# A change to a kernel

A Trainium2 kernel in raw Bass for eight cores. Each change is traced through the code before it is run; then its result is given, and at the end why.

## The inputs

From the reference program:

~~~python
kernel_name = 'mk_seq_preln_d1_jaxref_1024_5deb16'
def setup_inputs(seed: int = 0):
    np.random.seed(seed)
    _w = jnp.asarray
    def _L0_attn_setup():
        import jax, jax.numpy as jnp
        import numpy as np
        HEAD_SIZE = 64
        key = jax.random.key(seed)
        ks = jax.random.split(key, 5)
        B, N, D, H, E, O = (2, 2048, 1024, 16, HEAD_SIZE, 1024)
        return {'query': jax.random.normal(ks[0], (B, N, D), dtype=jnp.float32), 'Wq': jax.random.normal(ks[1], (H, D, E), dtype=jnp.float32) / np.sqrt(D), 'Wk': jax.random.normal(ks[2], (H, D, E), dtype=jnp.float32) / np.sqrt(D), 'Wv': jax.random.normal(ks[3], (H, D, E), dtype=jnp.float32) / np.sqrt(D), 'Wp': jax.random.normal(ks[4], (H * E, O), dtype=jnp.float32) / np.sqrt(H * E), 'bp': jnp.zeros((O,), dtype=jnp.float32)}
    _L0_attn_in = _L0_attn_setup()
    def _L0_ffn_setup():
        import jax, jax.numpy as jnp
        import numpy as np
        THRESHOLD = 0.1
        key = jax.random.key(seed)
        k1, k2, k3 = jax.random.split(key, 3)
        B, S, D, E = (4, 4096, 1024, 8)
        inputs = jax.random.normal(k1, (B, S, D), dtype=jnp.float32)
        gate_w = jax.random.normal(k2, (D, E), dtype=jnp.float32) * 0.02
        gate_b = jnp.zeros((E,), dtype=jnp.float32)
        expert_w = jax.random.normal(k3, (E, D, D), dtype=jnp.float32) * 0.02
        expert_b = jnp.zeros((E, D), dtype=jnp.float32)
        return {'inputs': inputs, 'gate_w': gate_w, 'gate_b': gate_b, 'expert_w': expert_w, 'expert_b': expert_b}
    _L0_ffn_in = _L0_ffn_setup()
    _d = {
        "L0_attn_query": _L0_attn_in["query"],
        "L0_attn_Wq": _L0_attn_in["Wq"],
        "L0_attn_Wk": _L0_attn_in["Wk"],
        "L0_attn_Wv": _L0_attn_in["Wv"],
        "L0_attn_Wp": _L0_attn_in["Wp"],
        "L0_attn_bp": _L0_attn_in["bp"],
        "L0_ffn_gate_w": _L0_ffn_in["gate_w"],
        "L0_ffn_gate_b": _L0_ffn_in["gate_b"],
        "L0_ffn_expert_w": _L0_ffn_in["expert_w"],
        "L0_ffn_expert_b": _L0_ffn_in["expert_b"],
    }
    _x0 = _d["L0_attn_query"]
    _d["L0_attn_query"] = jax.random.normal(jax.random.fold_in(jax.random.key(seed), 1), (4, 4096, 1024), dtype=_x0.dtype)
    del _x0
    return _d
~~~

## The kernel

This version passes the check below. Parts that the changes do not touch are left out, as marked.

~~~python
import numpy as np
from contextlib import ExitStack
import concourse.bass as bass
import concourse.mybir as mybir
from concourse.bass_utils import run_bass_kernel_spmd
F32 = mybir.dt.float32
BF16 = mybir.dt.bfloat16
AF = mybir.ActivationFunctionType
ALU = mybir.AluOpType
AX = mybir.AxisListType.X
CFG_FULL = dict(D=1024, H=16, NSEQ=4096, QH=2048, NE=8)
def build_program(cfg):
    D, H, NSEQ, QH, NE = (cfg[k] for k in ("D", "H", "NSEQ", "QH", "NE"))
    DC = D // 128
    NP = H // 2
    NT = QH // 128
    TB = 512
    NTB = NSEQ // TB
    NQB = QH // TB
    NCH = NSEQ // 128
    NB = NP * NQB
    NS = NB * NCH
    NTASK = NE * 2
    NOST = 4
    NEST = 4
    nc = bass.Bass(trn_type="TRN2", target_bir_lowering=False)
    def dram_in(name, shape):
        return nc.dram_tensor(name, shape, F32, kind="ExternalInput").ap()
# ... lines 29 to 33 left out
    bp = dram_in("bp", [1, D])
# ... lines 35 to 37 left out
    be = dram_in("be", [NE, D])
    idn = dram_in("idn", [128, 128])
    sel = dram_in("sel", [128, 128])
    y = nc.dram_tensor("y", [QH, D], F32, kind="ExternalOutput").ap()
    Kd = nc.dram_tensor("Kd", [NP, 128, 2, NSEQ], BF16, kind="Internal").ap()
    Qd = nc.dram_tensor("Qd", [NP, 128, 2, QH], BF16, kind="Internal").ap()
    Vd = nc.dram_tensor("Vd", [NP, 128, NCH, 256], BF16, kind="Internal").ap()
    es = ExitStack()
    with es:
        def sb(name, shape, dt=F32):
            return es.enter_context(nc.sbuf_tensor(name, shape, dt))
        ident = sb("ident", [128, 128])
# ... lines 50 to 56 left out
        gwh = sb("gwh", [128, DC * NE], BF16)
        gwl = sb("gwl", [128, DC * NE], BF16)
        gbr = sb("gbr", [128, NE])
        s_all = sb("s_all", [128, NT * NE])
        gsc = sb("gsc", [128, 6 * NE + 8])
        sTb = sb("sTb", [8, 128])
        base = (nc.sbuf_base + 63) // 64 * 64
        K1 = 1024
        def at(name, off, shape, dt=F32):
            return nc.alloc_sbuf_tensor_at(name, shape, dt, offset=base + off)
# ... lines 67 to 75 left out
        oh = at("oh", 104 * K1, [128, NP * QH], BF16)
        ol = at("ol", 136 * K1, [128, NP * QH], BF16)
        wph = at("wph", 168 * K1, [128, DC * D], BF16)
        wpl = at("wpl", 184 * K1, [128, DC * D], BF16)
# ... lines 80 to 89 left out
        wst = [at("wst%d" % i, 184 * K1 + 4 * K1 * i, [128, D]) for i in range(2)]
        ost = [at("ost%d" % i, 192 * K1 + 2 * K1 * i, [128, 2 * TB], BF16) for i in range(NOST)]
        acc = at("acc", 0, [128, NT * D])
        bpr = at("bpr", 64 * K1, [128, D])
        weh = [at("weh0", 70 * K1, [128, DC * TB], BF16), at("weh1", 168 * K1, [128, DC * TB], BF16)]
        wel = [at("wel0", 78 * K1, [128, DC * TB], BF16), at("wel1", 176 * K1, [128, DC * TB], BF16)]
        est = [at("est%d" % i, 86 * K1 + 2 * K1 * i, [128, TB]) for i in range(NEST)]
        ln2 = at("ln2", 94 * K1, [128, D])
        besb = at("besb", 98 * K1, [NE, D])
        xh2 = at("xh2", 104 * K1, [128, DC * QH], BF16)
        xl2 = at("xl2", 136 * K1, [128, DC * QH], BF16)
        def psum(on, name, w):
            return on.enter_context(nc.psum_tensor(name, [128, w], F32))
# ... lines 103 to 114 left out
            psP = [psum(e1, "psP%d" % i, 1024) for i in range(2)]
        def sm(name):
            return es.enter_context(nc.semaphore(name))
        tTr, tG, tS, tP, tB, tPj, tX, tGm, tSt, tBe, tY = (
            sm(n) for n in ("tTr", "tG", "tS", "tP", "tB", "tPj", "tX", "tGm", "tSt", "tBe", "tY"))
        aRs, aHi, aW, aG, aE, aD, aO, aWp, aGe, aSc, aEw = (
            sm(n) for n in ("aRs", "aHi", "aW", "aG", "aE", "aD", "aO", "aWp", "aGe", "aSc", "aEw"))
        vIn, vSt, vLn, vLo, vW, vG, vP, vR, vN, vO, vWp = (
            sm(n) for n in ("vIn", "vSt", "vLn", "vLo", "vW", "vG", "vP", "vR", "vN", "vO", "vWp"))
        vX, vZ, vNm, vS, vBe, vEw, vY = (sm(n) for n in ("vX", "vZ", "vNm", "vS", "vBe", "vEw", "vY"))
        dC, dP0, dP7, dBp, dBe, dO = (sm(n) for n in ("dC", "dP0", "dP7", "dBp", "dBe", "dO"))
        dX = [sm("dX%d" % i) for i in range(2)]
        dW = [sm("dW%d" % i) for i in range(2)]
# ... lines 128 to 134 left out
        def gens(tb):
            out = [("k", p) for p in range(NP)]
            if tb < NQB:
                out += [("q", p) for p in range(NP)]
            return out + [("v", (h, t)) for h in range(2) for t in range(4)]
        def first_gen(tb):
            return 24 * min(tb, NQB) + 16 * max(tb - NQB, 0)
        NG = first_gen(NTB)
        NLN = NSEQ // 128
        def side(tb, j):
            return (4 * (tb + 1) + j // 4, j % 4) if tb + 1 < NTB and j < 16 else (None, None)
        def weight_chunk(tb, j):
            return 8 + j if tb == 0 and j < 16 else None
        WSRC = [wk] * 8 + [wq] * 8 + [wv] * 8
        WHI = [wkh] * 8 + [wqh] * 8 + [wvh] * 8
        WLO = [wkl] * 8 + [wql] * 8 + [wvl] * 8
        def wcols(q):
            c = q % 8
            return slice(c * D, (c + 1) * D)
        def xt_half(buf, L, h):
            return bass.AP(buf[(L // 4) % 2], h * 4 * TB + (L % 4) * 128, [[DC * TB, 128], [TB, 4], [1, 128]])
        def x2_half(buf, t, h):
            return bass.AP(buf, h * 4 * QH + t * 128, [[DC * QH, 128], [QH, 4], [1, 128]])
        def out_parts(g, kind):
            o = ost[g % NOST]
            if kind == "v":
                return tuple(bass.AP(o, z * 128, [[2 * TB, 128], [256, 4], [1, 128]]) for z in range(2))
            return o[:, 0:TB], o[:, TB:2 * TB]
        def ph(b, s):
            return pb[b][:, s * 1024 + 1:(s + 1) * 1024:2]
        def steps_after(B):
            return (B + 1) * NCH
        DRIP = 8
        DW_ = TB // DRIP
        def sync_prog(e):
            def x_tile(L):
                if L >= 2:
                    e.wait_ge(vLn, L - 1)
                e.dma_start(xst[L % 2][:, :], xin[L * 128:(L + 1) * 128, :]).then_inc(dX[L % 2], 16)
            def w_chunk(q):
                c = q % 8
                if q >= 2:
                    e.wait_ge(vW, q - 1)
                e.dma_start(wst[q % 2][:, :], WSRC[q][c * 128:(c + 1) * 128, :]).then_inc(dW[q % 2], 16)
            x_tile(0)
            w_chunk(0)
            e.dma_start(ident[:, :], idn[:, :]).then_inc(dC, 16)
            x_tile(1)
            w_chunk(1)
            e.dma_start(selm[:, :], sel[:, :]).then_inc(dC, 16)
            e.dma_start(gstg[:, :].rearrange("p (c g) -> p c g", c=DC),
                        gw[:, :].rearrange("(c dp) g -> dp c g", dp=128)).then_inc(dC, 16)
            e.dma_start(gbr[:, :], gb[:, :].broadcast_to([128, NE])).then_inc(dC, 16)
            x_tile(2)
            w_chunk(2)
            w_chunk(3)
            x_tile(3)
            for q in range(4, 8):
                w_chunk(q)
            def first_pair(tb, sem):
                e.dma_start(kb[0][:, :].rearrange("p (z n) -> p z n", z=2)[:, :, tb * TB:(tb + 1) * TB],
                            Kd[0, :, :, tb * TB:(tb + 1) * TB]).then_inc(sem, 16)
                e.dma_start(vb[0][:, tb * 1024:(tb + 1) * 1024].rearrange("p (c f) -> p c f", c=4),
                            Vd[0, :, tb * 4:(tb + 1) * 4, :]).then_inc(sem, 16)
            def stored(g):
                for s in range(NOST):
                    n = (g - s) // NOST + 1
                    if n > 0:
                        e.wait_ge(dS[s], 16 * n)
# ... lines 204 to 226 left out
            def q_block(B):
                p, qb = divmod(B, NQB)
                b = B % 3
                if B >= 3:
                    e.wait_ge(tS, (B - 2) * NCH)
                e.dma_start(qb_[b][:, :].rearrange("p (z n) -> p z n", z=2),
                            Qd[p, :, :, qb * TB:(qb + 1) * TB]).then_inc(dQ[b], 16)
            stored(first_gen(NQB) - 1)
            q_block(0)
            q_block(1)
            stored(NG - 5)
            first_pair(NTB - 1, dP7)
            stored(NG - 1)
            nwp = 0
            for B in range(NB):
                p, qb = divmod(B, NQB)
                if qb == 0 and p + 1 < NP:
                    if p == 0:
                        e.wait_ge(tG, NG)
                    else:
                        e.wait_ge(tP, NQB * NCH * p)
                    e.dma_start(kb[(p + 1) % 2][:, :].rearrange("p (z n) -> p z n", z=2),
                                Kd[p + 1, :, :, :]).then_inc(dKV[(p + 1) % 2], 16)
# ... lines 250 to 259 left out
            def res_tile(t):
                e.dma_start(acc[:, t * D:(t + 1) * D], xin[t * 128:(t + 1) * 128, :]).then_inc(dR[t // 8], 16)
            e.wait_ge(tP, NQB * NCH * (NP - 1))
            for t in range(8):
                res_tile(t)
            e.wait_ge(tS, NS)
            e.dma_start(bpr[:, :], bp[:, :].broadcast_to([128, D])).then_inc(dBp, 16)
            e.wait_ge(tP, NS)
            for t in range(8, NT):
                res_tile(t)
            def expert_chunk(ti, c):
                ei, h = divmod(ti, 2)
                n = ti * DC + c
                if n >= NEST:
                    e.wait_ge(vEw, n - NEST + 1)
                e.dma_start(est[n % NEST][:, :], we[ei, c * 128:(c + 1) * 128, h * TB:(h + 1) * TB]).then_inc(dE[n % NEST], 16)
            for c in range(NEST):
                expert_chunk(0, c)
            e.wait_ge(vO, NB)
            e.dma_start(besb[:, :], be[:, :]).then_inc(dBe, 16)
            for c in range(NEST, DC):
                expert_chunk(0, c)
            for ti in range(1, NTASK):
                for c in range(DC):
                    expert_chunk(ti, c)
                    if ti == NTASK - 1:
# ... lines 286 to 291 left out
        def y_tile(e, ti, t):
            h = ti % 2
            e.wait_ge(vY, ti * NT + t + 1)
            e.dma_start(y[t * 128:(t + 1) * 128, h * TB:(h + 1) * TB],
                        acc[:, t * D + h * TB:t * D + (h + 1) * TB]).then_inc(dO, 16)
        def tensor_prog(e):
            def mm3(out, lh, ll, rh, rl, start, stop):
                e.matmul(out, lh, rh, start=start, stop=False)
                e.matmul(out, lh, rl, start=False, stop=False)
                return e.matmul(out, ll, rh, start=False, stop=stop)
# ... lines 302 to 390 left out
            def spread(B):
                e.wait_ge(aD, B + 1)
                if B >= 1:
                    e.wait_ge(vR, DRIP * B)
                e.matmul(psB[:, :], selm[:, :], den[:, :], start=True, stop=True).then_inc(tB, 1)
            def attend(k):
                for n in (2 * k, 2 * k + 1):
                    values(n)
                for n in (2 * k, 2 * k + 1):
                    sums(n)
# ... lines 401 to 412 left out
            def project_out(t):
                ps = psP[t % 2]
                if t >= 2:
                    e.wait_ge(vX, t - 1)
                else:
                    e.wait_ge(aE, NS)
                if t == 0:
                    e.wait_ge(vWp, 16)
                if t % 4 == 0:
                    e.wait_ge(vO, NB - NQB + t // 4 + 1)
                for p in range(NP):
                    os = slice(p * QH + t * 128, p * QH + (t + 1) * 128)
                    for h in range(2):
                        ws = slice(p * D + h * TB, p * D + (h + 1) * TB)
                        r = mm3(ps[:, h * TB:(h + 1) * TB], oh[:, os], ol[:, os], wph[:, ws], wpl[:, ws],
                                p == 0, p == NP - 1)
                r.then_inc(tPj, 1)
            def transposes2(t):
                L = NLN + t
                e.wait_ge(vLn, L + 1)
                if t >= 1:
                    e.wait_ge(vLo, 2 * L)
                else:
                    e.wait_ge(vN, NB)
                for h in range(2):
                    for j in range(4):
                        c = h * 4 + j
                        r = e.transpose(psX[:, c * 128:(c + 1) * 128], ln2[:, c * 128:(c + 1) * 128], ident[:, :])
                    r.then_inc(tTr, 1)
            def gate(t):
                e.wait_ge(vLo, 2 * (NLN + t + 1))
                if t >= 1:
                    e.wait_ge(vZ, t)
                if t >= 2:
                    e.wait_ge(aSc, t - 1)
                else:
                    e.wait_ge(aD, NB)
                for c in range(DC):
                    xs = slice(c * QH + t * 128, c * QH + (t + 1) * 128)
                    r = mm3(psM[:, 0:NE], xh2[:, xs], xl2[:, xs], gwh[:, c * NE:(c + 1) * NE],
                            gwl[:, c * NE:(c + 1) * NE], c == 0, c == DC - 1)
                r.then_inc(tGm, 1)
            def gates_turned(t):
                e.wait_ge(vS, t + 1)
                e.wait_ge(vZ, min(t + 2, NT))
                e.transpose(psM[0:NE, 128:256], s_all[:, t * NE:(t + 1) * NE], ident[:, :]).then_inc(tSt, 1)
            def expert_bias(t, h):
                if h == 0:
                    e.wait_ge(aSc, t + 1)
                    e.wait_ge(dBe, 16)
                if 2 * t + h > 0:
                    e.wait_ge(vBe, 2 * t + h)
                else:
                    e.wait_ge(vR, DRIP * NB)
                e.matmul(psE[:, :], sTb[0:NE, :], besb[0:NE, h * TB:(h + 1) * TB],
                         start=True, stop=True).then_inc(tBe, 1)
            def expert_tile(ti, t):
                sl = ti % 2
                n = ti * NT + t
                out = psP[(n // 2) % 2][:, (n % 2) * 512:(n % 2 + 1) * 512]
                if n >= 4:
                    e.wait_ge(vY, n - 3)
                else:
                    e.wait_ge(vX, NT)
                if t == 0:
                    e.wait_ge(vEw, DC * (ti + 1))
                if ti == 0:
                    e.wait_ge(vLo, 2 * (NLN + t + 1))
                for c in range(DC):
                    xs = slice(c * QH + t * 128, c * QH + (t + 1) * 128)
                    ws = slice(c * TB, (c + 1) * TB)
                    r = mm3(out, xh2[:, xs], xl2[:, xs], weh[sl][:, ws], wel[sl][:, ws], c == 0, c == DC - 1)
                r.then_inc(tY, 1)
            for i in range(NT + 4):
                if i < NT:
                    project_out(i)
                else:
                    expert_tile(0, i - NT)
                if 4 <= i:
                    gates_turned(i - 4)
                    expert_bias(i - 4, 0)
                if 1 <= i <= NT:
                    transposes2(i - 1)
                if 4 <= i:
                    expert_bias(i - 4, 1)
                if 2 <= i <= NT + 1:
                    gate(i - 2)
            for n in range(4, NTASK * NT):
                expert_tile(n // NT, n % NT)
        def scalar_prog(a):
            def root(L):
                a.wait_ge(vSt, L + 1)
                a.activation(stats[:, 3:4], stats[:, 2:3], AF.Sqrt).then_inc(aRs, 1)
            def upper(L):
                for h in range(2):
                    a.wait_ge(tTr, 2 * L + h + 1)
                    a.copy(xt_half(xth, L, h), psT[L % 2][:, h * 512:(h + 1) * 512]).then_inc(aHi, 1)
            def weight(q):
                a.wait_ge(dW[q % 2], 16 * (q // 2 + 1))
                a.copy(WHI[q][:, wcols(q)], wst[q % 2][:, :]).then_inc(aW, 1)
            for q in range(2):
                weight(q)
# ... lines 515 to 518 left out
                    weight(q)
            a.wait_ge(dC, 64)
            a.copy(gwh[:, :], gstg[:, :]).then_inc(aW, 1)
            for tb in range(NTB):
                for j, (kind, k) in enumerate(gens(tb)):
                    g = first_gen(tb) + j
                    q = weight_chunk(tb, j)
                    if q is not None:
                        weight(q)
                    hi, _ = out_parts(g, kind)
                    a.wait_ge(tG, g + 1)
                    if g >= NOST:
                        a.wait_ge(dS[g % NOST], 16 * (g // NOST))
                    src = psG[g % 4][:, :]
                    if kind == "v":
                        src = src.rearrange("t (p f) -> t p f", p=4)
                    a.copy(hi, src).then_inc(aG, 1)
                    L, phase = side(tb, j)
                    if phase == 0:
# ... lines 538 to 542 left out
            def expo(n):
                a.wait_ge(tS, n + 1)
                if n >= 4:
                    a.wait_ge(tP, n - 3)
                a.activation(pb[n % 4].bitcast(F32)[:, :], psS[n % 2][:, :], AF.Exp,
                             bias=negs[:, 0:1], scale=0.125).then_inc(aE, 1)
            def take_sums(B):
                a.wait_ge(tP, steps_after(B))
                if B >= 1:
                    a.wait_ge(tB, B)
                a.copy(den[:, :], psD[:, :]).then_inc(aD, 1)
            def out_upper(B):
                p, qb = divmod(B, NQB)
                a.wait_ge(vN, B + 1)
                a.copy(oh[:, p * QH + qb * TB:p * QH + (qb + 1) * TB], onr[:, :]).then_inc(aO, 1)
            def proj_weight(i):
                c, h = divmod(i, 2)
                a.wait_ge(dWp[i % 2], 16 * (i // 2 + 1))
                a.copy(wph[:, c * D + h * TB:c * D + (h + 1) * TB], wpst[i % 2][:, :]).then_inc(aWp, 1)
# ... lines 562 to 574 left out
            def upper2(t):
                for h in range(2):
                    a.wait_ge(tTr, 2 * (NLN + t) + h + 1)
                    if h == 0:
                        a.wait_ge(tPj, t + 1)
                    a.copy(x2_half(xh2, t, h), psX[:, h * 512:(h + 1) * 512]).then_inc(aHi, 1)
            def gate_exp(t):
                a.wait_ge(vNm, t + 1)
                a.activation(gsc[:, NE:2 * NE], gsc[:, 0:NE], AF.Exp,
                             bias=gsc[:, 6 * NE:6 * NE + 1], scale=1.0).then_inc(aGe, 1)
            def gates_out(t):
                a.wait_ge(tSt, t + 1)
                if t >= 1:
                    a.wait_ge(tBe, 2 * t)
                a.copy(sTb[0:NE, :], psM[0:NE, 128:256]).then_inc(aSc, 1)
            def expert_weight(ti, c):
                n = ti * DC + c
                sl = ti % 2
                a.wait_ge(dE[n % NEST], 16 * (n // NEST + 1))
                if c == 0:
                    if ti == 0:
                        a.wait_ge(tP, NS)
                    elif ti == 1:
                        a.wait_ge(tPj, NT)
                    else:
                        a.wait_ge(tY, NT * (ti - 1))
                a.copy(weh[sl][:, c * TB:(c + 1) * TB], est[n % NEST][:, :]).then_inc(aEw, 1)
            for i in range(NT + 4):
                if i < NT:
                    root(NLN + i)
                if 4 <= i:
                    gates_out(i - 4)
                if 1 <= i <= NT:
                    upper2(i - 1)
                if 2 <= i <= NT + 1:
                    gate_exp(i - 2)
                if i < DC:
                    expert_weight(0, i)
            for ti in range(1, NTASK):
                for c in range(DC):
                    expert_weight(ti, c)
        def vector_prog(v):
            def statistics(L, x):
                for h in range(2):
                    v.bn_stats(bst[:, 6 * h:6 * h + 6], x[:, h * 512:(h + 1) * 512])
                v.drain()
                v.bn_aggr(stats[:, 0:2], bst[:, :])
                v.drain()
                v.tensor_add(stats[:, 4:5], stats[:, 1:2], eps[:, :])
                v.drain()
                v.reciprocal(stats[:, 2:3], stats[:, 4:5]).then_inc(vSt, 1)
            def normalize(L, x, out):
                v.wait_ge(aRs, L + 1)
                v.scalar_tensor_tensor(stats[:, 5:6], stats[:, 0:1], -1.0, stats[:, 3:4], ALU.mult, ALU.mult)
                v.drain()
                v.tensor_scalar(out, x, stats[:, 3:4], stats[:, 5:6], ALU.mult, ALU.add).then_inc(vLn, 1)
            def stats_x(L):
                v.wait_ge(dX[L % 2], 16 * (L // 2 + 1))
                v.drain()
                statistics(L, xst[L % 2][:, :])
            def norm_x(L):
                if L >= 2:
                    v.wait_ge(tTr, 2 * (L - 1))
                normalize(L, xst[L % 2][:, :], lnx[L % 2][:, :])
            def lower(L):
                for h in range(2):
                    v.wait_ge(aHi, 2 * L + h + 1)
                    v.tensor_tensor(xt_half(xtl, L, h), psT[L % 2][:, h * 512:(h + 1) * 512],
                                    xt_half(xth, L, h), ALU.subtract).then_inc(vLo, 1)
            def weight(q):
                v.wait_ge(aW, q + 1 if q < 8 else q + 2)
                v.tensor_tensor(WLO[q][:, wcols(q)], wst[q % 2][:, :], WHI[q][:, wcols(q)],
                                ALU.subtract).then_inc(vW, 1)
            v.memset(eps[:, :], 1e-5)
            v.memset(negs[:, :], -16.0)
            v.memset(ones[:, :], 1.0).then_inc(vIn, 1)
            for q in range(2):
                weight(q)
            for L in range(4):
# ... lines 654 to 656 left out
                for q in (2 + 2 * L, 3 + 2 * L) if L < 3 else ():
                    weight(q)
            v.wait_ge(aW, 9)
            v.tensor_tensor(gwl[:, :], gstg[:, :], gwh[:, :], ALU.subtract)
            for tb in range(NTB):
                for j, (kind, k) in enumerate(gens(tb)):
                    g = first_gen(tb) + j
                    q = weight_chunk(tb, j)
# ... lines 665 to 668 left out
                    if kind == "v":
                        src = src.rearrange("t (p f) -> t p f", p=4)
                    v.wait_ge(aG, g + 1)
                    v.tensor_tensor(lo, src, hi, ALU.subtract).then_inc(vG, 1)
                    L, phase = side(tb, j)
                    if phase == 0:
# ... lines 675 to 679 left out
            def split(n):
                b = n % 4
                v.wait_ge(aE, n + 1)
                v.tensor_tensor(pl[b][:, :], pb[b].bitcast(F32)[:, :], pb[b][:, 1:2048:2],
                                ALU.subtract).then_inc(vP, 1)
            def invert(B, i):
                if i == 0:
                    v.wait_ge(tB, B + 1)
                v.reciprocal(rec[:, i * DW_:(i + 1) * DW_], psB[:, i * DW_:(i + 1) * DW_]).then_inc(vR, 1)
            def scale_out(B):
                v.drain()
                if B >= 1:
                    v.wait_ge(aO, B)
                v.tensor_tensor(onr[:, :], psO[B % 2][:, :], rec[:, :], ALU.mult).then_inc(vN, 1)
            def out_lower(B):
                p, qb = divmod(B, NQB)
                os = slice(p * QH + qb * TB, p * QH + (qb + 1) * TB)
                v.wait_ge(aO, B + 1)
                v.tensor_tensor(ol[:, os], onr[:, :], oh[:, os], ALU.subtract).then_inc(vO, 1)
            def proj_weight(i):
                c, h = divmod(i, 2)
                ws = slice(c * D + h * TB, c * D + (h + 1) * TB)
                v.wait_ge(aWp, i + 1)
                v.tensor_tensor(wpl[:, ws], wpst[i % 2][:, :], wph[:, ws], ALU.subtract).then_inc(vWp, 1)
            for n in range(NS):
                B, c = divmod(n, NCH)
# ... lines 706 to 716 left out
                invert(NB - 1, i)
            scale_out(NB - 1)
            out_lower(NB - 1)
            def add_bias(t):
                if t == 0:
                    v.wait_ge(dBp, 16)
                if t % 8 == 0:
                    v.wait_ge(dR[t // 8], 16 * 8)
                o = acc[:, t * D:(t + 1) * D]
                v.tensor_tensor(o, o, bpr[:, :], ALU.add)
            def add_proj(t):
                o = acc[:, t * D:(t + 1) * D]
                v.wait_ge(tPj, t + 1)
                v.drain()
                v.tensor_tensor(o, o, psP[t % 2][:, :], ALU.add).then_inc(vX, 1)
            def lower2(t):
                for h in range(2):
                    v.wait_ge(aHi, 2 * (NLN + t) + h + 1)
                    v.tensor_tensor(x2_half(xl2, t, h), psX[:, h * 512:(h + 1) * 512], x2_half(xh2, t, h),
                                    ALU.subtract).then_inc(vLo, 1)
            Z, E_, G_, K_, W_, S_ = 0, NE, 2 * NE, 3 * NE, 4 * NE, 6 * NE
            def gate_max(t):
                v.wait_ge(tGm, t + 1)
                v.tensor_add(gsc[:, Z:Z + NE], psM[:, 0:NE], gbr[:, :]).then_inc(vZ, 1)
                v.drain()
                v.reduce_max(gsc[:, S_:S_ + 1], gsc[:, Z:Z + NE], axis=AX, negate=True).then_inc(vNm, 1)
            def gate_weights(t):
                v.wait_ge(aGe, t + 1)
                v.reduce_sum(gsc[:, S_ + 1:S_ + 2], gsc[:, E_:E_ + NE], axis=AX)
                v.drain()
                v.reciprocal(gsc[:, S_ + 2:S_ + 3], gsc[:, S_ + 1:S_ + 2])
                v.drain()
                v.tensor_scalar(gsc[:, G_:G_ + NE], gsc[:, E_:E_ + NE], gsc[:, S_ + 2:S_ + 3], None, ALU.mult)
                v.drain()
                v.tensor_single_scalar(gsc[:, K_:K_ + NE], gsc[:, G_:G_ + NE], 0.1, ALU.is_ge)
                v.drain()
                v.tensor_mul(gsc[:, W_:W_ + NE], gsc[:, G_:G_ + NE], gsc[:, K_:K_ + NE])
                v.drain()
                v.reduce_sum(gsc[:, S_ + 3:S_ + 4], gsc[:, W_:W_ + NE], axis=AX)
                v.drain()
                v.reciprocal(gsc[:, S_ + 4:S_ + 5], gsc[:, S_ + 3:S_ + 4])
                v.drain()
                v.tensor_scalar(s_all[:, t * NE:(t + 1) * NE], gsc[:, W_:W_ + NE],
                                gsc[:, S_ + 4:S_ + 5], None, ALU.mult).then_inc(vS, 1)
            def add_expert_bias(t, h):
                o = acc[:, t * D + h * TB:t * D + (h + 1) * TB]
                v.wait_ge(tBe, 2 * t + h + 1)
                v.tensor_tensor(o, o, psE[:, :], ALU.add).then_inc(vBe, 1)
            def expert_weight(ti, c):
                n = ti * DC + c
                sl = ti % 2
                v.wait_ge(aEw, n + 1)
                v.tensor_tensor(wel[sl][:, c * TB:(c + 1) * TB], est[n % NEST][:, :],
                                weh[sl][:, c * TB:(c + 1) * TB], ALU.subtract).then_inc(vEw, 1)
            def add_expert(ti, t):
                ei, h = divmod(ti, 2)
                n = ti * NT + t
                o = acc[:, t * D + h * TB:t * D + (h + 1) * TB]
                v.wait_ge(tY, n + 1)
                v.scalar_tensor_tensor(o, psP[(n // 2) % 2][:, (n % 2) * 512:(n % 2 + 1) * 512],
                                       s_all[:, t * NE + ei:t * NE + ei + 1], o,
                                       ALU.mult, ALU.add).then_inc(vY, 1)
            for t in range(2):
                add_bias(t)
            for i in range(NT + 4):
                if i < NT:
                    if i + 2 < NT:
                        add_bias(i + 2)
                    add_proj(i)
                    v.drain()
                    statistics(NLN + i, acc[:, i * D:(i + 1) * D])
                    if i >= 1:
                        v.wait_ge(tTr, 2 * (NLN + i))
                    normalize(NLN + i, acc[:, i * D:(i + 1) * D], ln2[:, :])
                else:
                    add_expert(0, i - NT)
                if 4 <= i:
                    add_expert_bias(i - 4, 0)
                if 1 <= i <= NT:
                    lower2(i - 1)
                if 4 <= i:
                    add_expert_bias(i - 4, 1)
                if 3 <= i <= NT + 2:
                    gate_weights(i - 3)
                if 2 <= i <= NT + 1:
                    gate_max(i - 2)
                if i < DC:
                    expert_weight(0, i)
            for n in range(4, NTASK * NT):
                ti, t = divmod(n, NT)
                add_expert(ti, t)
                if ti == 0 and t == 4:
                    for c in range(5):
                        expert_weight(1, c)
                elif ti + 1 < NTASK and t < DC:
                    expert_weight(ti + 1, t)
        block.sync(sync_prog)
        block.tensor(tensor_prog)
# ... lines 815 to 817 left out
def _prep_inputs(cfg, L0_attn_query, Wq, Wk, Wv, Wp, bp, gate_w, gate_b,
                 expert_w, expert_b):
    D, H, NSEQ, QH, NE = (cfg["D"], cfg["H"], cfg["NSEQ"], cfg["QH"], cfg["NE"])
    NP = H // 2
    x = np.ascontiguousarray(np.asarray(L0_attn_query, dtype=np.float32))
    B = x.shape[0]
# ... lines 824 to 861 left out
def kernel(L0_attn_query, L0_attn_Wq, L0_attn_Wk, L0_attn_Wv, L0_attn_Wp,
# ... lines 863 to 870 left out
    B, NSEQ, D, QH = 4, cfg["NSEQ"], cfg["D"], cfg["QH"]
# ... lines 872 to 877 left out
~~~

## The check

Each version is built for the chip and then run in the instruction-level simulator with its race detector on. The run must end, and the outputs must be finite and agree with the reference within bounds. A version can fail by a data race, a semaphore race, a deadlock, NaN or inf, wrong values, a read of memory that it has not written, or a refusal by the build. The simulator fills memory that was never written with NaN and refuses most reads of bytes that still belong to an earlier tile. The race detector takes semaphore waits and drains, with what follows from them, as order. Queue order serves between TensorE's matmuls and transposes, except in the row-tile case below; on another engine it does not order a compute instruction's write after an earlier compute instruction's read, whatever the distance. It also counts as data races, when nothing orders them, two engines on one PSUM bank and 32-partition quadrant, reads included; two matmuls from different row tiles of one tiling mode into one bank and quadrant; and two Pool instructions in which different Q7 cores both read or both write the same 16 partitions, the cores being counted from each operand's start partition. A wait on an engine's compute instruction covers its earlier compute instructions. Most reads of SBUF or PSUM bytes last written under another tensor's name are refused, padding included.

## Change 1, to the kernel above

~~~diff
--- before.py
+++ after.py
@@ -58,8 +58,11 @@
         gwl = sb("gwl", [128, DC * NE], BF16)
         gbr = sb("gbr", [128, NE])
         s_all = sb("s_all", [128, NT * NE])
-        gsc = sb("gsc", [128, 6 * NE + 8])
-        sTb = sb("sTb", [8, 128])
+        gex = sb("gex", [128, NT * NE])
+        gkp = sb("gkp", [128, NT * NE])
+        gsm = sb("gsm", [128, 4 * NT])
+        onesk = sb("onesk", [128, 128], BF16)
+        identb = sb("identb", [128, 128], BF16)
         base = (nc.sbuf_base + 63) // 64 * 64
         K1 = 1024
         def at(name, off, shape, dt=F32):
@@ -90,12 +93,17 @@
         wst = [at("wst%d" % i, 184 * K1 + 4 * K1 * i, [128, D]) for i in range(2)]
         ost = [at("ost%d" % i, 192 * K1 + 2 * K1 * i, [128, 2 * TB], BF16) for i in range(NOST)]
         acc = at("acc", 0, [128, NT * D])
-        bpr = at("bpr", 64 * K1, [128, D])
+        bp32 = at("bp32", 64 * K1, [128, D])
+        bph = at("bph", 68 * K1, [128, D], BF16)
+        bpk = at("bpk", 200 * K1, [128, D], BF16)
         weh = [at("weh0", 70 * K1, [128, DC * TB], BF16), at("weh1", 168 * K1, [128, DC * TB], BF16)]
         wel = [at("wel0", 78 * K1, [128, DC * TB], BF16), at("wel1", 176 * K1, [128, DC * TB], BF16)]
         est = [at("est%d" % i, 86 * K1 + 2 * K1 * i, [128, TB]) for i in range(NEST)]
-        ln2 = at("ln2", 94 * K1, [128, D])
-        besb = at("besb", 98 * K1, [NE, D])
+        ln2 = [at("ln2%d" % i, 94 * K1 + 4 * K1 * i, [128, D]) for i in range(2)]
+        be32 = at("be32", 184 * K1, [128, D])
+        bek = at("bek", 188 * K1, [128, D], BF16)
+        s128 = at("s128", 190 * K1, [128, NT * 128], BF16)
+        sT = at("sT", 194 * K1, [128, NT * 128], BF16)
         xh2 = at("xh2", 104 * K1, [128, DC * QH], BF16)
         xl2 = at("xl2", 136 * K1, [128, DC * QH], BF16)
         def psum(on, name, w):
@@ -115,13 +123,14 @@
             psP = [psum(e1, "psP%d" % i, 1024) for i in range(2)]
         def sm(name):
             return es.enter_context(nc.semaphore(name))
-        tTr, tG, tS, tP, tB, tPj, tX, tGm, tSt, tBe, tY = (
-            sm(n) for n in ("tTr", "tG", "tS", "tP", "tB", "tPj", "tX", "tGm", "tSt", "tBe", "tY"))
-        aRs, aHi, aW, aG, aE, aD, aO, aWp, aGe, aSc, aEw = (
-            sm(n) for n in ("aRs", "aHi", "aW", "aG", "aE", "aD", "aO", "aWp", "aGe", "aSc", "aEw"))
+        tTr, tG, tS, tP, tB, tPj, tGm, tSt, tBe, tY = (
+            sm(n) for n in ("tTr", "tG", "tS", "tP", "tB", "tPj", "tGm", "tSt", "tBe", "tY"))
+        aRs, aHi, aW, aG, aE, aD, aO, aWp, aGe, aSc, aEw, aBp, aBe = (
+            sm(n) for n in ("aRs", "aHi", "aW", "aG", "aE", "aD", "aO", "aWp", "aGe", "aSc", "aEw", "aBp", "aBe"))
         vIn, vSt, vLn, vLo, vW, vG, vP, vR, vN, vO, vWp = (
             sm(n) for n in ("vIn", "vSt", "vLn", "vLo", "vW", "vG", "vP", "vR", "vN", "vO", "vWp"))
-        vX, vZ, vNm, vS, vBe, vEw, vY = (sm(n) for n in ("vX", "vZ", "vNm", "vS", "vBe", "vEw", "vY"))
+        vX, vZ, vS, vSh, vBp, vBk, vBe, vEw, vY = (
+            sm(n) for n in ("vX", "vZ", "vS", "vSh", "vBp", "vBk", "vBe", "vEw", "vY"))
         dC, dP0, dP7, dBp, dBe, dO = (sm(n) for n in ("dC", "dP0", "dP7", "dBp", "dBe", "dO"))
         dX = [sm("dX%d" % i) for i in range(2)]
         dW = [sm("dW%d" % i) for i in range(2)]
@@ -185,6 +194,8 @@
             e.dma_start(gstg[:, :].rearrange("p (c g) -> p c g", c=DC),
                         gw[:, :].rearrange("(c dp) g -> dp c g", dp=128)).then_inc(dC, 16)
             e.dma_start(gbr[:, :], gb[:, :].broadcast_to([128, NE])).then_inc(dC, 16)
+            for r in (0, 32):
+                e.dma_start(bp32[r:r + 1, :], bp[:, :]).then_inc(dBp, 16)
             x_tile(2)
             w_chunk(2)
             w_chunk(3)
@@ -232,6 +243,7 @@
                 e.dma_start(qb_[b][:, :].rearrange("p (z n) -> p z n", z=2),
                             Qd[p, :, :, qb * TB:(qb + 1) * TB]).then_inc(dQ[b], 16)
             stored(first_gen(NQB) - 1)
+            e.wait_ge(vBp, 1)
             q_block(0)
             q_block(1)
             stored(NG - 5)
@@ -262,8 +274,6 @@
             e.wait_ge(tP, NQB * NCH * (NP - 1))
             for t in range(8):
                 res_tile(t)
-            e.wait_ge(tS, NS)
-            e.dma_start(bpr[:, :], bp[:, :].broadcast_to([128, D])).then_inc(dBp, 16)
             e.wait_ge(tP, NS)
             for t in range(8, NT):
                 res_tile(t)
@@ -275,10 +285,11 @@
                 e.dma_start(est[n % NEST][:, :], we[ei, c * 128:(c + 1) * 128, h * TB:(h + 1) * TB]).then_inc(dE[n % NEST], 16)
             for c in range(NEST):
                 expert_chunk(0, c)
-            e.wait_ge(vO, NB)
-            e.dma_start(besb[:, :], be[:, :]).then_inc(dBe, 16)
             for c in range(NEST, DC):
                 expert_chunk(0, c)
+            e.wait_ge(tPj, NT)
+            for r in (0, 32, 64):
+                e.dma_start(be32[r:r + NE, :], be[:, :]).then_inc(dBe, 16)
             for ti in range(1, NTASK):
                 for c in range(DC):
                     expert_chunk(ti, c)
@@ -424,8 +435,11 @@
                     os = slice(p * QH + t * 128, p * QH + (t + 1) * 128)
                     for h in range(2):
                         ws = slice(p * D + h * TB, p * D + (h + 1) * TB)
-                        r = mm3(ps[:, h * TB:(h + 1) * TB], oh[:, os], ol[:, os], wph[:, ws], wpl[:, ws],
-                                p == 0, p == NP - 1)
+                        mm3(ps[:, h * TB:(h + 1) * TB], oh[:, os], ol[:, os], wph[:, ws], wpl[:, ws],
+                            p == 0, False)
+                for h in range(2):
+                    r = e.matmul(ps[:, h * TB:(h + 1) * TB], onesk[:, :], bpk[:, h * TB:(h + 1) * TB],
+                                 start=False, stop=True)
                 r.then_inc(tPj, 1)
             def transposes2(t):
                 L = NLN + t
@@ -437,34 +451,34 @@
                 for h in range(2):
                     for j in range(4):
                         c = h * 4 + j
-                        r = e.transpose(psX[:, c * 128:(c + 1) * 128], ln2[:, c * 128:(c + 1) * 128], ident[:, :])
+                        r = e.transpose(psX[:, c * 128:(c + 1) * 128], ln2[t % 2][:, c * 128:(c + 1) * 128],
+                                        ident[:, :])
                     r.then_inc(tTr, 1)
             def gate(t):
                 e.wait_ge(vLo, 2 * (NLN + t + 1))
-                if t >= 1:
-                    e.wait_ge(vZ, t)
-                if t >= 2:
-                    e.wait_ge(aSc, t - 1)
-                else:
+                if t == 0:
                     e.wait_ge(aD, NB)
                 for c in range(DC):
                     xs = slice(c * QH + t * 128, c * QH + (t + 1) * 128)
-                    r = mm3(psM[:, 0:NE], xh2[:, xs], xl2[:, xs], gwh[:, c * NE:(c + 1) * NE],
+                    r = mm3(psM[:, t * NE:(t + 1) * NE], xh2[:, xs], xl2[:, xs], gwh[:, c * NE:(c + 1) * NE],
                             gwl[:, c * NE:(c + 1) * NE], c == 0, c == DC - 1)
                 r.then_inc(tGm, 1)
             def gates_turned(t):
-                e.wait_ge(vS, t + 1)
-                e.wait_ge(vZ, min(t + 2, NT))
-                e.transpose(psM[0:NE, 128:256], s_all[:, t * NE:(t + 1) * NE], ident[:, :]).then_inc(tSt, 1)
-            def expert_bias(t, h):
-                if h == 0:
-                    e.wait_ge(aSc, t + 1)
-                    e.wait_ge(dBe, 16)
-                if 2 * t + h > 0:
-                    e.wait_ge(vBe, 2 * t + h)
+                if t == 0:
+                    e.wait_ge(vSh, 1)
+                if t >= 2:
+                    e.wait_ge(aSc, t - 1)
+                e.matmul(psM[:, 128 + (t % 2) * 128:256 + (t % 2) * 128], s128[:, t * 128:(t + 1) * 128],
+                         identb[:, :], start=True, stop=True).then_inc(tSt, 1)
+            def expert_bias(h, t):
+                n = h * NT + t
+                if n == 0:
+                    e.wait_ge(aSc, NT)
+                    e.wait_ge(vBk, 2)
+                    e.wait_ge(vR, DRIP * NB)
                 else:
-                    e.wait_ge(vR, DRIP * NB)
-                e.matmul(psE[:, :], sTb[0:NE, :], besb[0:NE, h * TB:(h + 1) * TB],
+                    e.wait_ge(vBe, n)
+                e.matmul(psE[:, :], sT[:, t * 128:(t + 1) * 128], bek[:, h * TB:(h + 1) * TB],
                          start=True, stop=True).then_inc(tBe, 1)
             def expert_tile(ti, t):
                 sl = ti % 2
@@ -473,7 +487,7 @@
                 if n >= 4:
                     e.wait_ge(vY, n - 3)
                 else:
-                    e.wait_ge(vX, NT)
+                    e.wait_ge(vX, NT - 1 + n // 2)
                 if t == 0:
                     e.wait_ge(vEw, DC * (ti + 1))
                 if ti == 0:
@@ -483,22 +497,22 @@
                     ws = slice(c * TB, (c + 1) * TB)
                     r = mm3(out, xh2[:, xs], xl2[:, xs], weh[sl][:, ws], wel[sl][:, ws], c == 0, c == DC - 1)
                 r.then_inc(tY, 1)
-            for i in range(NT + 4):
+            for i in range(NT + 2):
                 if i < NT:
                     project_out(i)
                 else:
                     expert_tile(0, i - NT)
-                if 4 <= i:
-                    gates_turned(i - 4)
-                    expert_bias(i - 4, 0)
                 if 1 <= i <= NT:
                     transposes2(i - 1)
-                if 4 <= i:
-                    expert_bias(i - 4, 1)
-                if 2 <= i <= NT + 1:
+                if i >= 2:
                     gate(i - 2)
-            for n in range(4, NTASK * NT):
-                expert_tile(n // NT, n % NT)
+            for n in range(2, NTASK * NT):
+                ti, t = divmod(n, NT)
+                expert_tile(ti, t)
+                if ti == 1:
+                    gates_turned(t)
+                elif ti in (2, 3):
+                    expert_bias(ti - 2, t)
         def scalar_prog(a):
             def root(L):
                 a.wait_ge(vSt, L + 1)
@@ -519,6 +533,10 @@
                     weight(q)
             a.wait_ge(dC, 64)
             a.copy(gwh[:, :], gstg[:, :]).then_inc(aW, 1)
+            a.wait_ge(dBp, 32)
+            for r in (0, 32):
+                a.copy(bph[r:r + 1, :], bp32[r:r + 1, :]).then_inc(aBp, 1)
+            a.copy(identb[:, :], ident[:, :]).then_inc(aBp, 1)
             for tb in range(NTB):
                 for j, (kind, k) in enumerate(gens(tb)):
                     g = first_gen(tb) + j
@@ -578,15 +596,18 @@
                     if h == 0:
                         a.wait_ge(tPj, t + 1)
                     a.copy(x2_half(xh2, t, h), psX[:, h * 512:(h + 1) * 512]).then_inc(aHi, 1)
-            def gate_exp(t):
-                a.wait_ge(vNm, t + 1)
-                a.activation(gsc[:, NE:2 * NE], gsc[:, 0:NE], AF.Exp,
-                             bias=gsc[:, 6 * NE:6 * NE + 1], scale=1.0).then_inc(aGe, 1)
+            def gate_exp():
+                a.wait_ge(vZ, 1)
+                a.activation(gex[:, :], gkp[:, :], AF.Exp).then_inc(aGe, 1)
             def gates_out(t):
                 a.wait_ge(tSt, t + 1)
-                if t >= 1:
-                    a.wait_ge(tBe, 2 * t)
-                a.copy(sTb[0:NE, :], psM[0:NE, 128:256]).then_inc(aSc, 1)
+                a.copy(sT[:, t * 128:(t + 1) * 128],
+                       psM[:, 128 + (t % 2) * 128:256 + (t % 2) * 128]).then_inc(aSc, 1)
+            def bias_upper():
+                a.wait_ge(dBe, 48)
+                a.wait_ge(vBk, 1)
+                for r in (0, 32, 64):
+                    a.copy(bek[r:r + NE, :], be32[r:r + NE, :]).then_inc(aBe, 1)
             def expert_weight(ti, c):
                 n = ti * DC + c
                 sl = ti % 2
@@ -599,18 +620,22 @@
                     else:
                         a.wait_ge(tY, NT * (ti - 1))
                 a.copy(weh[sl][:, c * TB:(c + 1) * TB], est[n % NEST][:, :]).then_inc(aEw, 1)
-            for i in range(NT + 4):
+            for i in range(NT + 1):
                 if i < NT:
                     root(NLN + i)
-                if 4 <= i:
-                    gates_out(i - 4)
-                if 1 <= i <= NT:
+                if i >= 1:
                     upper2(i - 1)
-                if 2 <= i <= NT + 1:
-                    gate_exp(i - 2)
                 if i < DC:
                     expert_weight(0, i)
-            for ti in range(1, NTASK):
+            gate_exp()
+            bias_upper()
+            for c in range(DC):
+                expert_weight(1, c)
+            for t in range(NT):
+                gates_out(t)
+                if t < DC:
+                    expert_weight(2, t)
+            for ti in range(3, NTASK):
                 for c in range(DC):
                     expert_weight(ti, c)
         def vector_prog(v):
@@ -647,6 +672,8 @@
                                 ALU.subtract).then_inc(vW, 1)
             v.memset(eps[:, :], 1e-5)
             v.memset(negs[:, :], -16.0)
+            v.memset(onesk[:, :], 1.0)
+            v.memset(bpk[:, :], 0.0)
             v.memset(ones[:, :], 1.0).then_inc(vIn, 1)
             for q in range(2):
                 weight(q)
@@ -658,6 +685,10 @@
                     weight(q)
             v.wait_ge(aW, 9)
             v.tensor_tensor(gwl[:, :], gstg[:, :], gwh[:, :], ALU.subtract)
+            v.wait_ge(aBp, 3)
+            v.drain()
+            v.tensor_copy(bpk[0:1, :], bph[0:1, :])
+            v.tensor_tensor(bpk[32:33, :], bp32[32:33, :], bph[32:33, :], ALU.subtract).then_inc(vBp, 1)
             for tb in range(NTB):
                 for j, (kind, k) in enumerate(gens(tb)):
                     g = first_gen(tb) + j
@@ -717,50 +748,62 @@
                 invert(NB - 1, i)
             scale_out(NB - 1)
             out_lower(NB - 1)
-            def add_bias(t):
-                if t == 0:
-                    v.wait_ge(dBp, 16)
+            def add_proj(t):
+                o = acc[:, t * D:(t + 1) * D]
                 if t % 8 == 0:
                     v.wait_ge(dR[t // 8], 16 * 8)
-                o = acc[:, t * D:(t + 1) * D]
-                v.tensor_tensor(o, o, bpr[:, :], ALU.add)
-            def add_proj(t):
-                o = acc[:, t * D:(t + 1) * D]
                 v.wait_ge(tPj, t + 1)
-                v.drain()
                 v.tensor_tensor(o, o, psP[t % 2][:, :], ALU.add).then_inc(vX, 1)
             def lower2(t):
                 for h in range(2):
                     v.wait_ge(aHi, 2 * (NLN + t) + h + 1)
                     v.tensor_tensor(x2_half(xl2, t, h), psX[:, h * 512:(h + 1) * 512], x2_half(xh2, t, h),
                                     ALU.subtract).then_inc(vLo, 1)
-            Z, E_, G_, K_, W_, S_ = 0, NE, 2 * NE, 3 * NE, 4 * NE, 6 * NE
-            def gate_max(t):
-                v.wait_ge(tGm, t + 1)
-                v.tensor_add(gsc[:, Z:Z + NE], psM[:, 0:NE], gbr[:, :]).then_inc(vZ, 1)
-                v.drain()
-                v.reduce_max(gsc[:, S_:S_ + 1], gsc[:, Z:Z + NE], axis=AX, negate=True).then_inc(vNm, 1)
-            def gate_weights(t):
-                v.wait_ge(aGe, t + 1)
-                v.reduce_sum(gsc[:, S_ + 1:S_ + 2], gsc[:, E_:E_ + NE], axis=AX)
-                v.drain()
-                v.reciprocal(gsc[:, S_ + 2:S_ + 3], gsc[:, S_ + 1:S_ + 2])
-                v.drain()
-                v.tensor_scalar(gsc[:, G_:G_ + NE], gsc[:, E_:E_ + NE], gsc[:, S_ + 2:S_ + 3], None, ALU.mult)
-                v.drain()
-                v.tensor_single_scalar(gsc[:, K_:K_ + NE], gsc[:, G_:G_ + NE], 0.1, ALU.is_ge)
-                v.drain()
-                v.tensor_mul(gsc[:, W_:W_ + NE], gsc[:, G_:G_ + NE], gsc[:, K_:K_ + NE])
-                v.drain()
-                v.reduce_sum(gsc[:, S_ + 3:S_ + 4], gsc[:, W_:W_ + NE], axis=AX)
-                v.drain()
-                v.reciprocal(gsc[:, S_ + 4:S_ + 5], gsc[:, S_ + 3:S_ + 4])
-                v.drain()
-                v.tensor_scalar(s_all[:, t * NE:(t + 1) * NE], gsc[:, W_:W_ + NE],
-                                gsc[:, S_ + 4:S_ + 5], None, ALU.mult).then_inc(vS, 1)
-            def add_expert_bias(t, h):
+            def by_tile(x, k=0):
+                return bass.AP(x, k * NT, [[4 * NT, 128], [1, NT], [0, NE]])
+            def grid(x):
+                return x[:, :].rearrange("p (t g) -> p t g", t=NT)
+            def gate_logits():
+                v.wait_ge(tGm, NT)
+                v.tensor_tensor(grid(gkp), psM[:, 0:NT * NE].rearrange("p (t g) -> p t g", t=NT),
+                                bass.AP(gbr, 0, [[NE, 128], [0, NT], [1, NE]]), ALU.add)
+                v.drain()
+                v.reduce_max(gsm[:, 0:NT], grid(gkp), axis=AX)
+                v.drain()
+                v.tensor_tensor(grid(gkp), grid(gkp), by_tile(gsm), ALU.subtract).then_inc(vZ, 1)
+            def gate_weights():
+                v.wait_ge(aGe, 1)
+                v.reduce_sum(gsm[:, 0:NT], grid(gex), axis=AX)
+                v.drain()
+                v.reciprocal(gsm[:, NT:2 * NT], gsm[:, 0:NT])
+                v.drain()
+                v.tensor_tensor(grid(gex), grid(gex), by_tile(gsm, 1), ALU.mult)
+                v.drain()
+                v.tensor_single_scalar(gkp[:, :], gex[:, :], 0.1, ALU.is_ge)
+                v.drain()
+                v.tensor_tensor(gkp[:, :], gkp[:, :], gex[:, :], ALU.mult)
+                v.drain()
+                v.reduce_sum(gsm[:, 2 * NT:3 * NT], grid(gkp), axis=AX)
+                v.drain()
+                v.reciprocal(gsm[:, 3 * NT:4 * NT], gsm[:, 2 * NT:3 * NT])
+                v.drain()
+                v.tensor_tensor(grid(s_all), grid(gkp), by_tile(gsm, 3), ALU.mult).then_inc(vS, 1)
+            def gate_parts():
+                def part(r):
+                    return bass.AP(s128, r, [[NT * 128, 128], [128, NT], [1, NE]])
+                v.tensor_copy(part(0), grid(s_all))
+                v.tensor_copy(part(32), grid(s_all))
+                v.drain()
+                v.tensor_tensor(part(64), grid(s_all), part(0), ALU.subtract).then_inc(vSh, 1)
+            def bias_lower():
+                v.wait_ge(aBe, 3)
+                v.tensor_tensor(bek[32:32 + NE, :], be32[32:32 + NE, :], bek[32:32 + NE, :],
+                                ALU.subtract).then_inc(vBk, 1)
+            def add_expert_bias(h, t):
+                n = h * NT + t
                 o = acc[:, t * D + h * TB:t * D + (h + 1) * TB]
-                v.wait_ge(tBe, 2 * t + h + 1)
+                v.wait_ge(tBe, n + 1)
+                v.drain()
                 v.tensor_tensor(o, o, psE[:, :], ALU.add).then_inc(vBe, 1)
             def expert_weight(ti, c):
                 n = ti * DC + c
@@ -776,39 +819,33 @@
                 v.scalar_tensor_tensor(o, psP[(n // 2) % 2][:, (n % 2) * 512:(n % 2 + 1) * 512],
                                        s_all[:, t * NE + ei:t * NE + ei + 1], o,
                                        ALU.mult, ALU.add).then_inc(vY, 1)
-            for t in range(2):
-                add_bias(t)
-            for i in range(NT + 4):
+            for i in range(NT + 1):
                 if i < NT:
-                    if i + 2 < NT:
-                        add_bias(i + 2)
                     add_proj(i)
                     v.drain()
                     statistics(NLN + i, acc[:, i * D:(i + 1) * D])
-                    if i >= 1:
-                        v.wait_ge(tTr, 2 * (NLN + i))
-                    normalize(NLN + i, acc[:, i * D:(i + 1) * D], ln2[:, :])
-                else:
-                    add_expert(0, i - NT)
-                if 4 <= i:
-                    add_expert_bias(i - 4, 0)
-                if 1 <= i <= NT:
+                    if i >= 2:
+                        v.wait_ge(tTr, 2 * (NLN + i - 1))
+                    normalize(NLN + i, acc[:, i * D:(i + 1) * D], ln2[i % 2][:, :])
+                if i >= 1:
                     lower2(i - 1)
-                if 4 <= i:
-                    add_expert_bias(i - 4, 1)
-                if 3 <= i <= NT + 2:
-                    gate_weights(i - 3)
-                if 2 <= i <= NT + 1:
-                    gate_max(i - 2)
                 if i < DC:
                     expert_weight(0, i)
-            for n in range(4, NTASK * NT):
+            v.wait_ge(tPj, NT)
+            v.memset(s128[:, :], 0.0)
+            v.memset(bek[:, :], 0.0).then_inc(vBk, 1)
+            gate_logits()
+            gate_weights()
+            v.drain()
+            for n in range(NTASK * NT):
                 ti, t = divmod(n, NT)
                 add_expert(ti, t)
-                if ti == 0 and t == 4:
-                    for c in range(5):
-                        expert_weight(1, c)
-                elif ti + 1 < NTASK and t < DC:
+                if n == 8:
+                    gate_parts()
+                    bias_lower()
+                if ti in (2, 3):
+                    add_expert_bias(ti - 2, t)
+                if ti + 1 < NTASK and t < DC:
                     expert_weight(ti + 1, t)
         block.sync(sync_prog)
         block.tensor(tensor_prog)
~~~

### Trace

1. The diff, hunk by hunk.
   - Small tensors: `gsc`, `sTb` go; `gex`, `gkp`, `gsm`, `onesk`, `identb` come.
   - Arena: `bp32` 64K, `bph` 68K, `bpk` 200K, second `ln2` at 98K, `be32` 184K, `bek` 188K, `s128` 190K, `sT` 194K.
   - Semaphores: `tX`, `vNm` go; `aBp`, `aBe`, `vSh`, `vBp`, `vBk` come.
   - Sync: two early `bp` rows on `dBp`; `vBp` wait before `q_block(0)`; three `be` loads after `tPj` NT; `bpr` and `besb` loads go.
   - Tensor: bias matmul in `project_out`; `gate` at columns `t*NE` of `psM`; `gates_turned` into two `psM` slots; `expert_bias(h, t)`; looser `vX` wait; new loop order.
   - Scalar: `bph` and `identb` copies, one `gate_exp`, `gates_out` into `sT`, `bias_upper`, new order.
   - Vector: memsets, `bpk` rows, batched gate, `gate_parts`, `bias_lower`, `add_expert_bias` with drain, new order.

2. Space. The small tensors grow by 512+512+256+256+256 minus 224 and 512, so 1056 bytes. The arena top goes from 200K (`wpl`, `ost`) to 202K (`bpk`). Lines 50 to 56 and 80 to 89 are left out, so the total cannot be formed; the growth is about 3 KiB.

3. Is `bpk` whole and ordered? `v.memset(bpk[:, :], 0.0)` fills all partitions. After `v.wait_ge(aBp, 3)` and `v.drain()`, row 0 gets the bf16 upper part and row 32 the remainder, from `bp32` row 32 and `bph` row 32, which share a quadrant. Scalar's `dBp` wait is 32, both DMAs in full. Ones times `bpk` sums the two rows, which is the bias. `project_out(0)` waits `vWp` 16, a later Vector instruction, which covers both memsets and rows. `start=False, stop=True` continues the group opened at `p == 0` in each half's own bank. Legal operands, right value.

4. Does the early use of 64K to 70K meet `qb_`? `q_block(0)` is issued after `vBp` 1; that increment covers the Vector reads and, through `aBp` 3, the Scalar ones. What else lies there in the first phase is in left-out lines.

5. `ln2` pair. `normalize` at i = 2 waits `tTr >= 2 * (NLN + 1)`, which is the end of the transposes of tile 0; at i = 15 it waits for tile 13. Slot i % 2 is therefore free each time. The 98K to 102K bytes were under `besb`, whose load waited `vO` NB; the new writer is Vector itself after `out_lower(NB - 1)`, with drains in `statistics` between. Closed by those drains and waits as far as the printed lines reach.

6. `psP` hand-over. Tiles n = 0, 1 use `psP[0]`, last read by `add_proj(14)`: `vX` 15, and 15 + 0 = 15. Tiles n = 2, 3 use `psP[1]`, last read by `add_proj(15)`: 15 + 1 = 16. The looser wait is exact.

7. The batched gate. `gate(t)` puts tile t at columns 8t to 8t+7 of `psM`, 0 to 127 in all. Each `start=True` clears written bits over the bank, but the Trainium skill's PSUM page says bits go and data stays, and the earlier groups are complete. `gate_logits` waits `tGm` 16 before its read. `gsm[:, 0:NT]` is read by the subtract and rewritten by `reduce_sum`; between them stand `vZ`, Scalar's exponential and `aGe` 1, so that is ordered. The other pairs have drains.

8. Three-part product. `s128` columns 0, 32, 64 hold upper, upper, lower scores; `bek` rows 0, 32, 64 hold upper, lower, upper bias. The memsets zero the rest. `bias_lower` works in place after `aBe` 3. The sum hi·hi + hi·lo + lo·hi is right. `be32`, `bek`, `s128` and `sT` lie under the old `wpl`, all first written after `tPj` 16, either directly or through `vBk`, `vSh` and `tSt`.

9. Is there a cycle? Vector at n = 8 needs `aBe` 3, which needs `dBe` 48, issued after `tPj` 16. Tensor's `gates_turned(0)` needs `vSh` 1, given at n = 8, while `expert_tile(1, 0)` needs only `vY` 13. Scalar reaches `gates_out(0)` after `expert_weight(1, 7)`. `expert_bias(0, 0)` needs `aSc` 16, all issued in ti = 1. No cycle.

10. The transposed scores. Tensor writes `psM[:, 128 + (t % 2) * 128:256 + (t % 2) * 128]` and Scalar copies the same slice after `tSt >= t + 1`. Slot 0 is columns 128 to 255, slot 1 columns 256 to 383. Bytes 512 to 1023 and 1024 to 1535 of `psM`: a bank is 2 KiB, so if `psM` starts on a bank both slots share it, in all four quadrants. Its declaration is left out, though `psP` (4 banks) with `psX` (2) and `psE` (1) leaves one bank for it.

11. What orders `gates_turned(1)` against `gates_out(0)`? The only back wait is `if t >= 2: e.wait_ge(aSc, t - 1)`. At t = 0: `vSh` 1. At t = 1: none. At t = 2: `aSc` 1, so `gates_out(0)` only, while `gates_out(1)` may be reading. At t = 15: `aSc` 14, so `gates_out(13)`, and `gates_out(14)` is free. Each write is thus kept off its own slot but not off the neighbour's read in the same bank.

12. Could another chain close it? Between them stands `expert_tile(1, 1)`, n = 17, waiting `vY` 14, which is `add_expert` number 13. Vector learns of `gates_out(0)` only through `expert_weight(2, 0)`, whose `aEw` 17 follows it on Scalar; that comes after `add_expert` number 16. The first expert tile whose `vY` wait carries this is n = 21, the tile before `gates_turned(5)`. For t = 1 no chain exists. The 24 matmuls between take time but are no order.

13. The removed code had `expert_bias(t, 0)` wait `aSc` t + 1 before the next turn of the tile; the new order drops that. The Trainium skill's PSUM page states that a TensorE write and a ScalarE read on one bank and quadrant collide even at disjoint columns, and asks for guarding by bank, not by address.

14. Weighing. The bias paths, the gate batch and the hand-overs hold. The fault is the two-slot scheme inside one bank: Scalar's read in `gates_out(t)` and Tensor's write in `gates_turned(t + 1)` have no order. It needs no special schedule for an order-based detector. The forecast is a data race, a PSUM bank conflict at the first pair, t = 0 and 1; left-out lines on `psM` are the remaining doubt.

Verdict before the run: it fails with a data race (chance of passing: 9 in 100).

### Result

The version failed with a data race.

~~~text
PsumBankConflict: PSUM bank conflict (core 0): PE WRITE(psM) and the earlier Activation READ(psM) both use PSUM bank 2, partitions 0-31, and nothing orders them: the earlier instruction is Activation instruction #1457 and engine PE is only synchronized with Activation instructions through #1456.
Prior Instruction I-36072 : ACT TensorCopy out=[dt.bfloat16@sT_104_set:[[2048, 128], [1, 128]]] in=[dt.float32@psM_set+128:[[512, 128], [1, 128]]]  update:S[aSc]++1
Current Instruction I-25868 :  PE Matmult out=[dt.float32@psM_set+256:[[512, 128], [1, 128]]] in=[dt.bfloat16@identb_set:[[128, 128], [1, 128]], dt.bfloat16@s128_103_set+128:[[2048, 128], [1, 128]]] start_tensor_calc=True stop_tensor_calc=True tile_size=(128, 128) tile_position=(0, 0)  update:S[tSt]++1
~~~

## Trying a fix

Steps 10 to 12 found it. The PE WRITE at `psM` column 256 is `gates_turned(1)`. The Activation READ at column 128, #1457, is `gates_out(0)`. Row step 512 makes `psM` one bank, bank 2. PE is synchronized only through #1456; `aSc` `t` from tile 1 must order each pair.

~~~diff
--- before.py
+++ after.py
@@ -467,6 +467,6 @@
                 if t == 0:
                     e.wait_ge(vSh, 1)
-                if t >= 2:
-                    e.wait_ge(aSc, t - 1)
+                if t >= 1:
+                    e.wait_ge(aSc, t)
                 e.matmul(psM[:, 128 + (t % 2) * 128:256 + (t % 2) * 128], s128[:, t * 128:(t + 1) * 128],
                          identb[:, :], start=True, stop=True).then_inc(tSt, 1)
~~~

`aSc` `t` is raised by `gates_out(t - 1)`, so its bank read ends before `gates_turned(t)` writes. That copy needs only `tSt` `t`, already issued, and `expert_weight(2, t - 2)`, whose `dE` load rests on older `vEw` counts, so no cycle appears. Space is unchanged. The bias products in tasks 2 and 3 have not yet run; their waits on `vBe`, `tBe` and `aSc` 16 check out on paper. Left-out lines and numerical bounds remain the risk. Chance of passing: 88 in 100.

The patched version passed the check.

The pass confirms that `aSc` `t` orders every pair and closes no cycle; the patched version was not run on a chip. The patch cures the fault. The overlap it gives up was never allowed inside one bank, so the second slot now buys nothing. The forecast's "`expert_weight(2, t - 2)`" is false at t = 1, where `expert_weight(1, 7)` precedes, and from t = 10. The same wait ahead of `expert_tile(1, t)` would also serve.

## Why change 1 failed

The deciding rule, from the Trainium skill's PSUM page, is order per bank and quadrant, not per address. Before the change `expert_bias(t, 0)` waited `aSc` t + 1, so the copy had ended before Tensor turned the next tile.

A chip would be exposed too: the page reports wrong reads and `PSUM_COLLISION` for a TensorE write against a ScalarE read. How often the matmuls between would leave an overlap was not run.

The trace in hindsight. The forecast before the first run was right, and steps 11 and 12 decided it. Recounted, n = 21 waits `vY` 18, the first value given after Vector's `expert_weight(2, 0)`.

Step 9 is false at "`expert_tile(1, 0)` needs only `vY` 13": at t = 0 it also waits `vEw` 16. Vector gives that with `expert_weight(1, 7)` after n = 7, so no cycle follows.

Step 10 inferred the bank layout from left-out declarations; the message settles it. Steps 2, 4 and 5 rested partly on left-out lines; the patched version, which keeps those parts, passed.

To carry over. When a PSUM result is split into two alternating slots, check whether both slots lie in one bank and share a 32-partition quadrant. If so, a wait that covers only the same slot's last reader leaves the neighbour's read unordered against the next matmul, unless another chain of waits orders it.
